# A change to a kernel

A Trainium2 kernel in raw Bass. Each change is traced through the code before it is run; then its result is given, and at the end why.

## The kernel

This version passes the check below. Parts that the changes do not touch are left out, as marked.

~~~python
from contextlib import ExitStack
import numpy as np
import concourse.bass as bass
from concourse import mybir
F32 = mybir.dt.float32
BF16 = mybir.dt.bfloat16
I32 = mybir.dt.int32
ALU = mybir.AluOpType
ACT = mybir.ActivationFunctionType
AX = mybir.AxisListType
B = 16
NIMG, NTXT = 64, 77
# ... lines 13 to 22 left out
PAIR = 2 * T
NPAIR = B // 2
ds = bass.ds
def bcast(ap, axis, shape):
    return ap.unsqueeze(axis).broadcast_to(shape)
class Scope:
# ... lines 29 to 37 left out
    def sb(self, name, shape, dt=F32):
        return self.ctx.enter_context(self.nc.sbuf_tensor(f"{self.tag}_{name}", shape, dt))
# ... lines 40 to 42 left out
    def sems(self, *names):
        return [self.sem(n) for n in names]
class Norm:
    def __init__(self, s, tag, q, w, mean_ps, var_ps, ones, eps, center=True, xc=None, sq=None):
# ... lines 47 to 51 left out
        self.x_ready, self.mean_ready, self.centered, self.squared, self.var_ready, self.logvar, \
            self.rstd_ready, self.normed = s.sems(*(f"{tag}_{x}" for x in (
# ... lines 54 to 87 left out
    def dve(self, nc, dve, v, x, out):
        if self.center:
            dve.wait_ge(self.mean_ready, v)
            nc.vector.tensor_tensor(self.split(self.xc[:, :, :]), self.split(x),
                                    bcast(self.mean_ps, 1, [P, KD, self.q, self.w]),
# ... lines 93 to 95 left out
        nc.vector.tensor_tensor(out, src, bcast(self.rstd[:, :], 1, [P, KD, self.q * self.w]), ALU.mult)\
            .then_inc(self.normed, 1)
class NormAll:
    def __init__(self, s, tag, PS, ones, eps, xc, center=True, view=lambda ap: ap,
                 sq=None, rstd=None):
        self.PS, self.ones, self.eps, self.xc, self.center, self.view = PS, ones, eps, xc, center, view
        self.sq = s.sb(f"{tag}_sq", [P, 2, KD, PAIR]) if sq is None else sq
        self.rstd = s.sb(f"{tag}_rstd", [P, N]) if rstd is None else rstd
        self.start, self.mean_ready, self.centered, self.squared, self.var_ready, self.var_kept, self.logvar, \
            self.rstd_ready, self.entered = s.sems(*(f"{tag}_{x}" for x in (
# ... lines 106 to 139 left out
    def dve(self, nc, dve, x=None):
# ... lines 141 to 144 left out
        if self.center:
            with dve.Fori(0, NPAIR // 2) as ii:
                for o in range(2):
                    dve.wait_ge(self.mean_ready, ii * 2 + (o + 1))
                    nc.vector.tensor_tensor(self.xc(ii * 2 + o), self.view(x(ii * 2 + o)),
                                            self.view(bcast(self.PS[0:P, o, 0:PAIR], 1, [P, KD, PAIR])),
# ... lines 151 to 159 left out
    def scale(self, i):
        return self.view(bcast(self.rstd[:, ds(i * PAIR, PAIR)], 1, [P, KD, PAIR]))
class FeedForward:
    def __init__(self, s, n, PS, bank, w1, b1, w2):
        self.n, self.PS, self.bank, self.w1, self.b1, self.w2 = n, PS, bank, w1, b1, w2
        self.hid = s.sb("ff_hid", [128, FC, n])
        self.in_ready, self.hid_summed, self.hid_ready, self.out_summed = s.sems(
            "ff_in_ready", "ff_hid_summed", "ff_hid_ready", "ff_out_summed")
    def pe(self, nc, pe, v, x):
# ... lines 169 to 181 left out
        mm.then_inc(self.out_summed, 1)
# ... lines 183 to 187 left out
def tokenizer(nc, dr, PS, C, h):
# ... lines 189 to 194 left out
    with ExitStack() as ctx:
# ... lines 196 to 223 left out
        loaded, patch_summed, y1_ready, gained = s.sems(
            "loaded", "patch_summed", "y1_ready", "gained")
        yb_ready, qk_summed, qk_ready, v_summed, v_ready, scored, maxed, shifted, exped, summed, inverted, probs, \
            turned, pT_ready, mixed, oT_ready, projected, x2_ready, h_ready = s.sems(
# ... lines 228 to 301 left out
        def _(act):
            act.wait_ge(loaded, ALL)
            with act.Fori(0, NL) as i:
# ... lines 305 to 310 left out
                act.wait_ge(ff.out_summed, i + 1)
# ... lines 312 to 319 left out
                nc.scalar.activation(pT[:, :, :], PS[0:NIMG, 0:3, :].rearrange("p a (b t) -> p (a b) t", t=NIMG),
                                     ACT.Copy).then_inc(pT_ready, 1)
                act.wait_ge(mixed, i + 1)
                nc.scalar.activation(oT[:, :, :], PS[:, 3, 0:QC * WT].rearrange("p (c t) -> p c t", t=WT),
                                     ACT.Copy).then_inc(oT_ready, 1)
            with act.Fori(0, NL) as i:
                ff.act(nc, act, i + NL)
        @block.vector
        def _(dve):
            dve.wait_ge(loaded, ALL)
            with dve.Fori(0, NL) as i:
                ln.dve(nc, dve, i + 1, emb[:, :, :], emb[:, :, :])
                dve.wait_ge(ln.normed, i + 1)
                for m in range(KD):
                    op = nc.vector.tensor_scalar(xg[:, m, :], emb[:, m, :], vec[:, 1, m:m + 1], vec[:, 2, m:m + 1],
                                                 ALU.mult, ALU.add)
                op.then_inc(gained, 1)
                dve.wait_ge(gained, i + 1)
                for m in range(KD):
                    op = nc.vector.tensor_tensor(
                        ident[:, m, ds(i * NB, NB)].rearrange("p (b t) -> p b t", t=NIMG),
                        xg[:, m, :].rearrange("p (b t) -> p b t", t=NIMG),
                        bcast(pos[:, m, :], 1, [P, NB // NIMG, NIMG]), ALU.add)
                op.then_inc(ff.in_ready, 1)
            with dve.Fori(0, NW) as i:
                dve.wait_ge(y1_ready, NL)
                nc.vector.tensor_copy(yb[:, :, :], y1[:, :, ds(i * WT, WT)]).then_inc(yb_ready, 1)
                for a in range(2):
                    dve.wait_ge(qk_summed, 2 * i + (a + 1))
                    nc.vector.tensor_tensor(qk[:, a, :, :], PS[:, a, 0:QC * WT].rearrange("p (c t) -> p c t", t=WT),
                                            bcast(bqk[:, a, :], 2, [128, QC, WT]), ALU.add).then_inc(qk_ready, 1)
                dve.wait_ge(v_summed, i + 1)
                nc.vector.tensor_tensor(v[:, :, :], PS[0:NIMG, 2:4, 0:QC * 128],
                                        bcast(bv[:, :], 1, [NIMG, 2, QC * 128]), ALU.add).then_inc(v_ready, 1)
                sc = PS[0:NIMG, 4:8, 0:6 * NIMG].rearrange("p j (n t) -> p j n t", t=NIMG)
                dve.wait_ge(scored, i + 1)
                nc.vector.reduce_max(mx[:, :, :], sc, AX.X).then_inc(maxed, 1)
                dve.wait_ge(maxed, i + 1)
                for j in range(4):
                    op = nc.vector.tensor_tensor(sx[:, j, :, :], sc[:, j, :, :], bcast(mx[:, j, :], 2, [NIMG, 6, NIMG]),
                                                 ALU.subtract)
                op.then_inc(shifted, 1)
                dve.wait_ge(exped, i + 1)
                nc.vector.reduce_sum(mx[:, :, :], ex[:, :, :, :], AX.X).then_inc(summed, 1)
                dve.wait_ge(summed, i + 1)
                nc.vector.reciprocal(mx[:, :, :], mx[:, :, :]).then_inc(inverted, 1)
                dve.wait_ge(inverted, i + 1)
                for j in range(4):
                    op = nc.vector.tensor_tensor(ex[:, j, :, :], ex[:, j, :, :], bcast(mx[:, j, :], 2, [NIMG, 6, NIMG]),
                                                 ALU.mult)
                op.then_inc(probs, 1)
                dve.wait_ge(projected, i + 1)
                for m in range(KD):
                    op = nc.vector.scalar_tensor_tensor(
                        out=x2[:, m, ds(i * WT, WT)], in0=PS[0:P, 4, m * WT:(m + 1) * WT], scalar=vec[:, 4, m:m + 1],
                        in1=ident[:, m, ds(i * WT, WT)], op0=ALU.add, op1=ALU.add)
                op.then_inc(x2_ready, 1)
            dve.wait_ge(x2_ready, NW)
            with dve.Fori(0, NL) as i:
                nc.vector.sem_inc(ff.in_ready, 1)
                dve.wait_ge(ff.out_summed, i + NL + 1)
                for m in range(KD):
                    op = nc.vector.scalar_tensor_tensor(
                        out=h4[:, m, ds(i * 8, 8), 0:NIMG],
                        in0=PS[0:P, 4 + m, :].rearrange("p (b t) -> p b t", t=NIMG), scalar=vec[:, 3, m:m + 1],
                        in1=x2[:, m, ds(i * NB, NB)].rearrange("p (b t) -> p b t", t=NIMG), op0=ALU.add, op1=ALU.add)
                op.then_inc(h_ready, 1)
                dve.wait_ge(h_ready, i + 1)
def mamba(nc, dr, PS, C, h):
    L, DI, DS, DC, DR = 4, 384, 16, 4, 12
    CT = DI // 128
    NV = L * NPAIR
    SQ = 4
    UC = DS // SQ
    NU = CT * UC
    UW = SQ * PAIR
    RB = 3
    BC = 2 * DS
    HALF = CT * T
    NT = CT * DC
# ... lines 400 to 405 stand in the diff
        winx = s.sb("winx", [P, KD, DI])
        winz = s.sb("winz", [P, KD, DI])
        wcv = s.sb("wcv", [128, NT, 128])
        wx = s.sb("wx", [128, CT, R])
        wdt = s.sb("wdt", [R + 1, DI])
        rows = nc.dram_tensor("ssm_rows", (2, BC, PAIR), F32, kind="Internal").ap()
        wout = s.sb("wout", [128, CT, D])
        cmat = s.sb("cmat", [P, KD, D])
        nvec = s.sb("nvec", [P, (L + 1) * 2 * KD])
        fvec = s.sb("fvec", [P, 2, KD])
        vecs = s.sb("vecs", [128, L + 1, VW])
        dsk = s.sb("dsk", [128, (L + 1) * CT])
        vc = [s.sb(f"vc{p}", [128, VW]) for p in range(2)]
        hn = s.sb("hn", [P, KD, PAIR])
        sq = s.sb("sq", [P, 2, KD, T])
        rstd = s.sb("rstd", [P, 2, T])
        xs = [s.sb(f"xs{p}", [128, CT, PAIR]) for p in range(2)]
        sz = [s.sb(f"sz{p}", [128, CT, PAIR]) for p in range(2)]
        dt = [s.sb(f"dt{p}", [128, CT, PAIR]) for p in range(2)]
        xr = s.sb("xr", [128, CT, PAIR])
        us = s.sb("us", [128, CT, PAIR])
        gt = [s.sb(f"gt{p}", [128, CT, PAIR]) for p in range(2)]
        bb = s.sb("bb", [128, DS, PAIR])
        cb = [s.sb(f"cb{p}", [128, DS, PAIR]) for p in range(2)]
        sp = s.sb("sp", [128, CT, PAIR])
        bcf = s.sb("bcf", [R + 1, PAIR])
# ... lines 432 to 437 stand in the diff
        assert 2 * UW + PAIR <= 5 * 512
        both = PS[:, 5:7, 0:HALF]
        y = PS[:, 7, 0:PAIR]
        halves = lambda ap: ap.rearrange("p c t -> p (c t)").rearrange("p (a t) -> p a t", a=2)
        banks = PS[:, 5:7, :].rearrange("p a b -> p (a b)")
        def batches(c):
            ap = banks[:, 0:1024].rearrange("p (a b) -> p a b", b=512)
            if c == 1:
                return banks[:, 2 * T:2 * T + 2 * (512 - 2 * T)].rearrange("p (a t) -> p a t", a=2)[:, :, 0:T]
            return ap[:, c // 2, c // 2 * T:c // 2 * T + PAIR].rearrange("p (a t) -> p a t", a=2)
        loaded, wl_x, wl_cv, wl_z, wl_low, wl_dt, wl_out, zeroed, first_ready, a_exp, a_ready, vc_ready = s.sems(
            "loaded", "wl_x", "wl_cv", "wl_z", "wl_low", "wl_dt", "wl_out", "zeroed", "first_ready", "a_exp", "a_ready",
            "vc_ready")
        centered, squared, varred, logv, rstd_ready, scaled, hn_ready = s.sems(
            "centered", "squared", "varred", "logv", "rstd_ready", "scaled", "hn_ready")
        xin_summed, xr_ready, conv_summed, x_kept, z_summed, sz_ready, xs_ready, low_summed, low_ready, dt_summed, sp_abs, \
            sp_exp, sp_ready, dt_ready, us_ready, restart, rows_stored, u_copied = s.sems(
                "xin_summed", "xr_ready", "conv_summed", "x_kept", "z_summed", "sz_ready", "xs_ready", "low_summed",
                "low_ready", "dt_summed", "sp_abs", "sp_exp", "sp_ready", "dt_ready", "us_ready", "restart",
# ... lines 457 to 464 stand in the diff
        first, last = (NormAll(s, tag, PS, C.ones, C.eps5, pairs(res),
                               sq=da[2][0:P, :].rearrange("p (o k t) -> p o k t", o=2, k=KD),
                               rstd=cb[1][0:P, 0:NPAIR, :].rearrange("p a t -> p (a t)")) for tag in ("first", "last"))
        smalls = [(fvec[:, :, :], "ssm_fvec"), (nvec[:, :], "ssm_nvec"), (vecs[:, :, :], "ssm_vecs"),
                  (dsk[:, :], "ssm_dsk"), (cmat[:, :, :], "center")]
        NS = 16 * len(smalls)
        layer = lambda n: n // NPAIR
        cols = lambda n: ds((n % NPAIR) * PAIR, PAIR)
        block = ctx.enter_context(nc.Block())
        @block.sync
        def _(sync):
            for dst, name in smalls:
                sync.dma_start(dst, dr[name]).then_inc(loaded, 16)
            def matrices(l):
                if l:
                    sync.wait_ge(xin_summed, NPAIR * l)
                sync.dma_start(winx[:, :, :], dr["ssm_winx"][l]).then_inc(wl_x, 16)
                if l:
                    sync.wait_ge(conv_summed, NPAIR * l)
                sync.dma_start(wcv[:, :, :], dr["ssm_wcv"][l]).then_inc(wl_cv, 16)
                if l:
                    sync.wait_ge(z_summed, NPAIR * l)
                sync.dma_start(winz[:, :, :], dr["ssm_winz"][l]).then_inc(wl_z, 16)
                if l:
                    sync.wait_ge(low_summed, NPAIR * l)
                sync.dma_start(wx[:, :, :], dr["ssm_wx"][l]).then_inc(wl_low, 16)
                if l:
                    sync.wait_ge(dt_summed, NPAIR * l)
                sync.dma_start(wdt[BC:R + 1, :], dr["ssm_wdt"][l]).then_inc(wl_dt, 16)
            def tables(n, p, hot=True):
                sync.wait_ge(low_ready, n + 1)
                sync.dma_start(rows[p], bcf[0:BC, :]).then_inc(rows_stored, 16)
                sync.wait_ge(rows_stored, n * 16 + 16)
                if hot:
                    sync.wait_ge(weighted, n * NU - 9)
                for q in range(UC):
                    src = rows[p, DS + q * SQ:DS + (q + 1) * SQ].rearrange("a t -> (a t)").partition_broadcast(128)
                    sync.dma_start(cb[p][:, q * SQ:(q + 1) * SQ, :].rearrange("p a t -> p (a t)"), src)\
# ... lines 503 to 509 stand in the diff
            matrices(0)
            sync.dma_start(wout[:, :, :], dr["ssm_wout"][0]).then_inc(wl_out, 16)
            tables(0, 0, False)
            for l in range(L):
                n0 = NPAIR * l
                if l:
                    tables(n0, 0)
                    sync.wait_ge(out_summed, n0 + 1)
                    sync.dma_start(wout[:, :, :], dr["ssm_wout"][l]).then_inc(wl_out, 16)
                tables(n0 + 1, 1)
                with sync.Fori(0, NPAIR // 2 - 1) as tt:
                    for p in range(2):
                        tables(tt * 2 + (n0 + 2 + p), p)
                if l + 1 < L:
                    matrices(l + 1)
                else:
                    for sem in (wl_x, wl_cv, wl_z, wl_low, wl_dt):
                        sync.wait_ge(sem, 16 * L)
                        nc.sync.sem_inc(sem, 16)
            tables(NV, 0)
            sync.wait_ge(loaded, NS)
            sync.wait_ge(wl_out, 16 * L + 16)
            for q in range(UC):
                sync.wait_ge(c_loaded[q], 16 * NV + 16)
                sync.wait_ge(b_loaded[q], 16 * NV + 16)
        @block.tensor
        def _(pe):
            def center(m, hot=True):
                if hot:
                    pe.wait_ge(res_ready, m - 1)
                for b in range(2):
                    for o in range(KD):
                        for k in range(KD):
                            mm = nc.tensor.matmul(PS[0:P, 5 + b, o * T:(o + 1) * T], cmat[:, k, o * P:(o + 1) * P],
                                                  res[:, k, ds((m % NPAIR) * PAIR + b * T, T)],
                                                  start=k == 0, stop=k == KD - 1)
                mm.then_inc(centered, 1)
            def variance(m):
                pe.wait_ge(squared, m + 1)
                for b in range(2):
                    for k in range(KD):
                        mm = nc.tensor.matmul(PS[0:P, 5 + b, PAIR:PAIR + T], C.ones[:, :], sq[:, b, k, :],
                                              start=k == 0, stop=k == KD - 1)
                mm.then_inc(varred, 1)
            def project(dst, w, p_done):
                for c, t0, t1 in ((0, 0, PAIR), (1, 0, T), (1, T, PAIR), (2, 0, PAIR)):
                    at = c * PAIR + t0
                    for k in range(KD):
                        mm = nc.tensor.matmul(PS[:, 5 + at // HALF, at % HALF:at % HALF + t1 - t0],
                                              w[:, k, c * 128:(c + 1) * 128], hn[:, k, t0:t1],
                                              start=k == 0, stop=k == KD - 1)
                mm.then_inc(p_done, 1)
            def x_proj(n):
                pe.wait_ge(hn_ready, n + 1)
                pe.wait_ge(wl_x, layer(n) * 16 + 16)
                project(both, winx, xin_summed)
            def convolve(n):
                pe.wait_ge(wl_cv, layer(n) * 16 + 16)
                pe.wait_ge(xr_ready, n + 1)
                for c, b0, b1 in ((0, 0, 2), (1, 0, 1), (1, 1, 2), (2, 0, 2)):
                    at = (c * 2 + b0) * T
                    dst = PS[:, 5 + at // HALF, at % HALF:at % HALF + (b1 - b0) * T].rearrange("p (b t) -> p b t", t=T)
                    src = xr[:, c, b0 * T:b1 * T].rearrange("p (b t) -> p b t", t=T)
                    for back in range(DC):
                        mm = nc.tensor.matmul(dst[:, :, back:T], wcv[:, c * DC + DC - 1 - back, :],
                                              src[:, :, 0:T - back], start=back == 0, stop=back == DC - 1)
                mm.then_inc(conv_summed, 1)
            def z_proj(n):
                pe.wait_ge(wl_z, layer(n) * 16 + 16)
                pe.wait_ge(x_kept, n + 1)
                project(both, winz, z_summed)
            def low_rank(n, p):
                pe.wait_ge(wl_low, layer(n) * 16 + 16)
                pe.wait_ge(xs_ready, n + 1)
                pe.wait_ge(sz_ready, n + 1)
                for c in range(CT):
                    mm = nc.tensor.matmul(PS[0:R, 5, 0:PAIR], wx[:, c, :], xs[p][:, c, :], start=c == 0,
                                          stop=c == CT - 1)
                mm.then_inc(low_summed, 1)
            def steps(n):
# ... lines 590 to 597 left out
            def reduce(v, u):
                q, c = u % UC, u // UC
                pe.wait_ge(weighted, v * NU + (u + 4))
                if q == 0:
                    pe.wait_ge(y_taken, v * CT + (c + 4))
                for i in range(SQ):
                    mm = nc.tensor.matmul(y, C.ident[:, :], hc[u % RB][:, i * PAIR:(i + 1) * PAIR],
                                          start=q == 0 and i == 0, stop=q == UC - 1 and i == SQ - 1)
                mm.then_inc(reduced, 1)
            def out_proj(v, p, hot=True):
                pe.wait_ge(gated, v * CT + (CT + 1))
# ... lines 609 to 615 left out
                mm.then_inc(out_summed, 1)
# ... lines 617 to 621 left out
            nc.tensor.matmul(y, C.ident[:, :], hc[0][:, 0:PAIR], start=True, stop=False).then_inc(reduced, 1)
# ... lines 623 to 632 left out
            def tile(v, p):
                n, o = v + 1, 1 - p
                for u in range(NU):
                    if u < 2:
                        reduce(v - 1, NU - 2 + u)
# ... lines 638 to 658 left out
            reduce(NV - 1, NU - 2)
            reduce(NV - 1, NU - 1)
            pe.wait_ge(scaled, NV + 2)
            out_proj(NV, 1, False)
            pe.wait_ge(res_ready, NV + 1)
            last.pe(nc, pe, lambda k, i: res[:, k, ds(i * PAIR, PAIR)])
        @block.scalar
        def _(act):
# ... lines 667 to 692 left out
            def convolved(n, p, hot=True):
                act.wait_ge(conv_summed, n + 1)
                if hot:
                    act.wait_ge(y_taken, n * CT + 1)
# ... lines 697 to 700 left out
            def silu(n, p, hot=True):
# ... lines 702 to 704 left out
                if hot:
                    act.wait_ge(gated, n * CT + 1)
                nc.scalar.activation(halves(sz[p][:, :, :]), both, ACT.Silu).then_inc(sz_ready, 1)
                nc.scalar.preload_act_table_set(LOG_EXP)
            def low_copy(n, hot=True):
                act.wait_ge(low_summed, n + 1)
                if hot:
                    act.wait_ge(rows_stored, n * 16)
                nc.scalar.activation(bcf[0:R, :], PS[0:R, 5, 0:PAIR], ACT.Copy).then_inc(low_ready, 1)
            def softplus(n, hot=True):
                act.wait_ge(dt_summed, n + 1)
                if hot:
                    act.wait_ge(dt_ready, n)
                nc.scalar.activation(halves(sp[:, :, :]), both, ACT.Abs).then_inc(sp_abs, 1)
                act.wait_ge(sp_abs, n + 1)
                nc.scalar.activation(sp[:, :, :], sp[:, :, :], ACT.Exp, scale=-1.0).then_inc(sp_exp, 1)
                act.wait_ge(sp_exp, n + 1)
                nc.scalar.activation(sp[:, :, :], sp[:, :, :], ACT.Ln, bias=1.0).then_inc(sp_ready, 1)
            def decay(v, p, u):
                c, q = u // UC, u % UC
                if u == 0:
                    act.wait_ge(restart, v + 1)
                act.wait_ge(scanned, v * NU + (u + 1))
                for i in range(SQ):
                    at = CT + c * DS + q * SQ + i
                    op = nc.scalar.activation(da[u % RB][:, i * PAIR:(i + 1) * PAIR], dt[p][:, c, :], ACT.Exp,
                                              scale=vc[p][:, at:at + 1])
                op.then_inc(da_ready, 1)
            nc.scalar.preload_act_table_set(LOG_EXP)
            first.act(nc, act)
            act.wait_ge(loaded, NS)
            act.wait_ge(zeroed, 7)
            am = vecs[:, :, CT:VW]
            nc.scalar.activation(am, am, ACT.Exp).then_inc(a_exp, 1)
            act.wait_ge(a_ready, 1)
            vectors(0, 0)
            square(0)
            deviation(0)
            affine(0)
            keep_x(0)
            convolved(0, 0, False)
            silu(0, 0, False)
            low_copy(0, False)
            softplus(0, False)
            square(1)
            deviation(1)
            affine(1)
            decay(0, 0, 0)
            decay(0, 0, 1)
            vectors(1, 1)
            def tile(v, p):
                n, o = v + 1, 1 - p
                for u in range(NU):
                    if u + 2 < NU:
                        decay(v, p, u + 2)
                    else:
                        decay(n, o, u + 2 - NU)
                    if u == 1:
                        keep_x(n)
                    elif u == 2:
                        convolved(n, o)
                    elif u == 3:
                        silu(n, o)
                    elif u == 4:
                        low_copy(n)
                    elif u == 5:
                        softplus(n)
                    elif u == 9:
                        square(v + 2)
                    elif u == 10:
                        deviation(v + 2)
                    elif u == 11:
                        vectors(v + 2, p)
                        affine(v + 2)
            with act.Fori(0, NV // 2) as vv:
                for p in range(2):
                    tile(vv * 2 + p, p)
            act.wait_ge(res_ready, NV + 1)
            last.act(nc, act)
        @block.gpsimd
        def _(pool):
            def products(n, p, hot=True):
# ... lines 787 to 792 stand in the diff
                pool.memset(dt[p][:, :, :].rearrange("p c (b t) -> p (c b) t", t=T)[:, :, 0:1], RESTART)\
                    .then_inc(restart, 1)
            def gate(v, p, c):
                pool.wait_ge(y_taken, v * CT + (c + 5))
                nc.gpsimd.tensor_tensor(gt[p][:, c, :], gt[p][:, c, :], sz[p][:, c, :], ALU.mult).then_inc(gated, 1)
            def weigh(v, p, u):
                c, q = u // UC, u % UC
                pool.wait_ge(scanned, v * NU + (u + 4))
                pool.wait_ge(reduced, v * NU + (u + 1))
                if c == 0:
                    pool.wait_ge(c_loaded[q], v * 16 + 16)
# ... lines 804 to 818 stand in the diff
                        gate(v, p, 0)
                    elif u == 7:
                        products(n, o)
                    elif u == 10:
                        gate(v, p, 1)
                    weigh(v, p, u)
            with pool.Fori(0, NV // 2) as vv:
                for p in range(2):
                    tile(vv * 2 + p, p)
            gate(NV - 1, 1, CT - 1)
        @block.vector
        def _(dve):
            def scale(m, hot=True):
                dve.wait_ge(rstd_ready, m + 1)
                if hot:
                    dve.wait_ge(z_summed, m)
                nc.vector.tensor_tensor(hn[:, :, :].rearrange("p k (b t) -> p b k t", t=T),
                                        PS[0:P, 5:7, 0:PAIR].rearrange("p b (k t) -> p b k t", t=T),
                                        bcast(rstd[:, :, :], 2, [P, 2, KD, T]), ALU.mult).then_inc(scaled, 1)
            def step_sizes(n, p):
                dve.wait_ge(sp_ready, n + 1)
                nc.vector.scalar_tensor_tensor(out=halves(dt[p][:, :, :]), in0=both, scalar=0.0,
                                               in1=halves(sp[:, :, :]), op0=ALU.max, op1=ALU.add)\
                    .then_inc(dt_ready, 1)
            def copy_u(v, c, hot=True):
# ... lines 844 to 865 stand in the diff
                nc.vector.scalar_tensor_tensor(out=gt[p][:, c, :], in0=xs[p][:, c, :],
                                               scalar=dsk[:, ds(layer(v + NPAIR) * CT + c, 1)], in1=y,
                                               op0=ALU.mult, op1=ALU.add).then_inc(y_taken, 1)
            def residual(v):
                dve.wait_ge(out_summed, v + 1)
                at = res[:, :, cols(v + (NPAIR - 1))]
                nc.vector.tensor_tensor(at, at, PS[0:P, 5:7, 0:PAIR], ALU.add).then_inc(res_ready, 1)
            nc.vector.sem_inc(scanned, 3)
            nc.vector.sem_inc(weighted, 3)
            nc.vector.sem_inc(y_taken, 3)
            nc.vector.sem_inc(gated, 3)
            nc.vector.sem_inc(wl_out, 16)
            nc.vector.memset(bcf[BC:R + 1, :], 1.0).then_inc(zeroed, 1)
            first.dve(nc, dve, pairs(h))
            with dve.Fori(0, NPAIR) as i:
                nc.vector.tensor_tensor(first.xc(i), first.xc(i), first.scale(i), ALU.mult).then_inc(first_ready, 1)
            dve.wait_ge(loaded, NS)
            dve.wait_ge(a_exp, 1)
            am = vecs[:, :, CT:VW]
            nc.vector.tensor_scalar(am, am, -1.0, -2e-18, ALU.mult, ALU.min).then_inc(a_ready, 1)
            scale(0, False)
# ... lines 887 to 901 stand in the diff
                        copy_u(v, 1)
                    elif u == 5:
                        finish(v, p, 0)
                    elif u == 6:
                        step_sizes(n, o)
                        copy_u(v, 2)
                    elif u == 8:
                        residual(v)
                    elif u == 9:
                        finish(v, p, 1)
                    elif u == 10:
                        copy_u(n, 0)
                    elif u == 11:
                        scale(v + 2)
            with dve.Fori(0, NV // 2) as vv:
                for p in range(2):
                    tile(vv * 2 + p, p)
            finish(NV - 1, 1, CT - 1)
            residual(NV)
            dve.wait_ge(loaded, NS)
            last.dve(nc, dve, pairs(res))
            with dve.Fori(0, NPAIR) as i:
                nc.vector.tensor_tensor(last.xc(i), last.xc(i), last.scale(i), ALU.mult).then_inc(last_scaled, 1)
                dve.wait_ge(last_scaled, i + 1)
                for m in range(KD):
                    op = nc.vector.tensor_scalar(res[:, m, ds(i * PAIR, PAIR)], res[:, m, ds(i * PAIR, PAIR)],
                                                 fvec[:, 0, m:m + 1], fvec[:, 1, m:m + 1], ALU.mult, ALU.add)
                op.then_inc(final_ready, 1)
                dve.wait_ge(final_ready, i + 1)
                nc.vector.tensor_tensor(pairs(h)(i), pairs(h)(i), last.xc(i), ALU.add).then_inc(h_ready, 1)
            dve.wait_ge(h_ready, NPAIR)
def experts(nc, dr, PS, C, h):
    E = 8
    G = E + 1
    TW = 94
    NT = N // TW
    NTILE = N // PAIR
    HT = (E * D + FF) // 128
    NPR = HT // 2
    HI = 64
    NSLOT = 3 * E // 2 + 1
    HOME = [4, 5, 7, 6, 4]
    with ExitStack() as ctx:
        s = Scope(nc, ctx, "moe")
        gate_rows = nc.dram_tensor("moe_gate_rows", (G, N), F32, kind="Internal").ap()
        cm = s.sb("cm", [P, KD, 256])
        sums = s.sb("sums", [128, 128])
        wra = s.sb("wra", [128, G])
        wrb = s.sb("wrb", [HI, G])
        sgb = s.sb("sgb", [TW, 1])
        rank = s.sb("rank", [TW, E])
        gb = s.sb("gb", [128, 2, NSLOT, PAIR])
        wg = s.sb("wg", [128, HT * 128])
        wu = s.sb("wu", [128, HT * 128])
        wb = s.sb("wb", [128, HT * 128])
        wda = s.sb("wda", [128, HT, 128])
        wdb = s.sb("wdb", [128, HT, HI])
        xa = s.sb("xa", [128, N])
        xb = s.sb("xb", [128, N])
        sqa = s.sb("sqa", [128, 2, PAIR])
        sqb = s.sb("sqb", [HI, 2, PAIR])
        rstd = s.sb("rstd", [128, 2, PAIR])
        eps = s.sb("eps", [128, 1])
        pr = s.sb("pr", [TW, NT, E])
        pr2 = s.sb("pr2", [TW, NT, E])
        c1 = s.sb("c1", [TW, NT, E])
        c2 = s.sb("c2", [TW, NT, E])
        m1 = s.sb("m1", [TW, NT])
        m2 = s.sb("m2", [TW, NT])
        mm_ = s.sb("mm_", [TW, NT])
        al = s.sb("al", [TW, NT])
        gates = s.sb("gates", [TW, NT, G])
        gT = s.sb("gT", [G, N])
        sg = s.sb("sg", [128, 3, PAIR])
        gu = s.sb("gu", [128, 4, PAIR])
        hid = s.sb("hid", [128, 4, PAIR])
        first, small, loaded, blank, centered, squared, varred, logvar, rstd_ready, x_ready, routed, shifted, exped, \
            step, al_in, al_exp, gates_ready, turned, gT_ready, gate_summed, up_summed, silu_ready, gu_ready, \
            gT_stored, hid_ready, down_done, half_added, h_ready = s.sems(
                "first", "small", "loaded", "blank", "centered", "squared", "varred", "logvar", "rstd_ready", "x_ready",
# ... lines 982 to 984 left out
        gb_loaded = s.sems(*(f"gb_loaded{b}{half}" for b in range(2) for half in range(2)))
# ... lines 986 to 1137 left out
        def _(dve):
# ... lines 1139 to 1153 left out
            rk = bcast(rank[:, :], 1, sh)
            lg = PS[0:TW, 6, 0:NT * G].rearrange("p (t g) -> p t g", g=G)
            link(V.reduce_max(m1[:, :], lg[:, :, 0:E], AX.X))
            V.tensor_tensor(pr[:, :, :], lg[:, :, 0:E], bcast(m1[:, :], 2, sh), ALU.subtract).then_inc(shifted, 1)
# ... lines 1158 to 1161 left out
            link(V.tensor_tensor(pr[:, :, :], pr[:, :, :], bcast(m1[:, :], 2, sh), ALU.mult))
            link(V.reduce_max(m1[:, :], pr[:, :, :], AX.X))
            link(V.tensor_tensor(c1[:, :, :], pr[:, :, :], bcast(m1[:, :], 2, sh), ALU.is_equal))
            link(V.tensor_tensor(c1[:, :, :], c1[:, :, :], rk, ALU.mult))
            link(V.reduce_max(mm_[:, :], c1[:, :, :], AX.X))
            link(V.tensor_tensor(c1[:, :, :], c1[:, :, :], bcast(mm_[:, :], 2, sh), ALU.is_equal))
# ... lines 1168 to 1170 left out
            link(V.tensor_tensor(c2[:, :, :], pr2[:, :, :], bcast(m2[:, :], 2, sh), ALU.is_equal))
            link(V.tensor_tensor(c2[:, :, :], c2[:, :, :], rk, ALU.mult))
            link(V.reduce_max(mm_[:, :], c2[:, :, :], AX.X))
            link(V.tensor_tensor(c2[:, :, :], c2[:, :, :], bcast(mm_[:, :], 2, sh), ALU.is_equal))
# ... lines 1175 to 1184 left out
            link(V.tensor_tensor(c1[:, :, :], c1[:, :, :], bcast(m1[:, :], 2, sh), ALU.mult))
            link(V.tensor_tensor(c2[:, :, :], c2[:, :, :], bcast(m2[:, :], 2, sh), ALU.mult))
            V.tensor_tensor(gates[:, :, 0:E], c1[:, :, :], c2[:, :, :], ALU.add).then_inc(gates_ready, 1)
            def gated(H):
# ... lines 1189 to 1194 left out
            def weighted(H):
# ... lines 1196 to 1215 left out
            for R in range(NTILE * NPR):
                gated(2 * R)
                gated(2 * R + 1)
                weighted(2 * R)
                weighted(2 * R + 1)
# ... lines 1221 to 1224 left out
class SoftPass:
    def __init__(self, s, tag, PS, bank, ident, pick, same):
        self.PS, self.bank, self.ident, self.pick, self.same = PS, bank, ident, pick, same
# ... lines 1228 to 1231 left out
        self.scored, self.maxed, self.shifted, self.qa_ready, self.turned, self.e_ready, self.entered = s.sems(*(
# ... lines 1233 to 1246 left out
    def dve_max(self, nc, dve, b, part):
# ... lines 1248 to 1256 left out
        nc.vector.tensor_tensor(self.mr[:, :, :], bcast(self.mt[:, :], 2, [128, QC, 13]),
                                bcast(self.pick[:, :], 1, [128, QC, 13]), ALU.mult).then_inc(self.maxed, 1)
# ... lines 1259 to 1295 left out
def attention(nc, dr, PS, C, h):
# ... lines 1297 to 1302 left out
    with ExitStack() as ctx:
# ... lines 1304 to 1348 left out
        loaded, padded, xn_ready, cur_ready, q_summed, q_ready, k_summed, k_ready, vk_summed, vk_ready, \
            vr_summed, vr_ready, z_summed, logged, inv_ready, rows_stored, entered, pool_entered = s.sems(
# ... lines 1351 to 1353 left out
        rb_loaded = s.sems("rb_loaded0", "rb_loaded1")
        q_held, k_held, v_held, wvt_ready, sums_ready, ratio, differed, acc_ready, w_summed, qs_ready, mixed, ob_ready, \
            z_spread, z_logged, rz_ready, on_ready, projected, h_ready = s.sems(
# ... lines 1357 to 1375 left out
        def _(sp):
            for dst, name in loads:
                sp.dma_start(dst, dr[name]).then_inc(loaded, 16)
            def body(i, p, on_):
# ... lines 1380 to 1385 left out
                for g in range(2):
                    if "V" in on_:
                        sp.wait_ge(ratio, i * HALVES + (6 * g + 6))
                    for j in range(4):
                        for sign in range(2):
                            r0 = j * 32 + g * 16 + sign * 8
                            src = bcast(rows[1 - p, r0:r0 + 8], 1, [8, DH, QC * T])
# ... lines 1393 to 1398 left out
        def _(pe):
# ... lines 1400 to 1455 left out
            def body(i, p, on_):
                o = 1 - p
                A, H, S, V, VT = "A" in on_, "H" in on_, "S" in on_, "V" in on_, "VT" in on_
# ... lines 1459 to 1531 left out
        def _(act):
# ... lines 1533 to 1547 left out
            def body(i, p, on_):
                o = 1 - p
                A, H, S, V, VT = "A" in on_, "H" in on_, "S" in on_, "V" in on_, "VT" in on_
# ... lines 1551 to 1600 left out
        def _(pool):
# ... lines 1602 to 1633 left out
            def tilted(i, p, k, hot):
# ... lines 1635 to 1640 left out
                def pair(jp):
                    n0 = 4 * c + 2 * jp
                    nc.gpsimd.tensor_tensor(
                        wvt[kb][:, 2 * jp:2 * jp + 2, :, :, :].rearrange("p j s e d -> p j (s e) d"),
                        bcast(tilt[p][:, n0:n0 + 2, g, :, :].rearrange("p n s e -> p n (s e)"), 3, [128, 2, DH, DH]),
                        bcast(v[p][:, n0:n0 + 2, :], 2, [128, 2, DH, DH]), ALU.mult).then_inc(wvt_ready, 1)
                pair(0)
                nc.gpsimd.tensor_tensor(
                    wvtr[kb][:, :, :, :].rearrange("p s e d -> p (s e) d"),
                    bcast(tiltr[p][:, c, g, :, :].rearrange("p s e -> p (s e)"), 2, [128, DH, DH]),
                    bcast(vr[p][:, c, :], 1, [128, DH, DH]), ALU.mult).then_inc(wvt_ready, 1)
# ... lines 1652 to 1665 left out
        def _(dve):
# ... lines 1667 to 1692 left out
            def body(i, p, on_):
                o = 1 - p
                A, H, S, V, VT = "A" in on_, "H" in on_, "S" in on_, "V" in on_, "VT" in on_
                m, n, b = i + 1, i + 2, i - 1
                for u in range(24):
                    work = (i - 1, 11) if u == 0 and VT else (i, u // 2 - 1) if u and u % 2 == 0 and V else None
                    if S and u == 4:
                        dve.wait_ge(w_summed, b + 1)
                        dve.wait_ge(q_held, b + 1)
                        V_.tensor_tensor(qs[:, :, :], qh[o][:, :, :], bcast(PS[:, 6, 0:QC], 2, [128, QC, KW]), ALU.mult)\
# ... lines 1703 to 1736 left out
def switch(nc, dr, PS, C, h, out):
# ... lines 1738 to 1747 left out
    with ExitStack() as ctx:
# ... lines 1749 to 1800 left out
        first, small, eps_ready, wr_ready, centered, wrc_ready, turned, copied, seen, mv_ready, logged, rooted, routed, \
            scaled, shifted, exped, affine_ready, affined, weighted, based, marked, step, oh_ready, counted, \
            kept_ready, ranked, sorted_, blank, emptied, scattered, ob_ready, pre_stored, xt_turned, xT_ready, \
            up_summed, hid_ready, down_summed, y_ready = s.sems(
                "first", "small", "eps_ready", "wr_ready", "centered", "wrc_ready", "turned", "copied", "seen",
                "mv_ready", "logged", "rooted", "routed", "scaled", "shifted", "exped", "affine_ready", "affined",
                "weighted", "based", "marked", "step", "oh_ready", "counted", "kept_ready", "ranked", "sorted", "blank",
                "emptied", "scattered", "ob_ready", "pre_stored", "xt_turned", "xT_ready", "up_summed", "hid_ready",
                "down_summed", "y_ready")
        wloaded = s.sems(*(f"wloaded{b}" for b in range(U)))
        xloaded = s.sems(*(f"xloaded{b}" for b in range(U)))
        ystored = s.sems("ystored0", "ystored1")
# ... lines 1813 to 1975 left out
        def _(pool):
# ... lines 1977 to 1982 left out
            for t in range(NT):
                pool.wait_ge(affined, t + 1)
                nc.gpsimd.tensor_tensor(rows[:, t, 0:D], rows[:, t, 0:D], lnwb[:, :], ALU.mult).then_inc(weighted, 1)
# ... lines 1986 to 1989 left out
            pool.wait_ge(weighted, NT)
# ... lines 1991 to 2004 left out
        def _(dve):
# ... lines 2006 to 2029 left out
            link(V.tensor_tensor(lg[:, :, :], PS[0:TW, 6, 0:NT * E].rearrange("p (t e) -> p t e", e=E),
                                 bcast(scale[:, :], 2, sh), ALU.mult))
            link(V.reduce_max(m1[:, :], lg[:, :, :], AX.X))
            V.tensor_tensor(lg[:, :, :], lg[:, :, :], bcast(m1[:, :], 2, sh), ALU.subtract).then_inc(shifted, 1)
# ... lines 2034 to 2041 left out
            link(V.tensor_tensor(lg[:, :, :], lg[:, :, :], bcast(m1[:, :], 2, sh), ALU.mult))
            link(V.reduce_max(m1[:, :], lg[:, :, :], AX.X))
            link(V.tensor_tensor(oh[:, :, :], lg[:, :, :], bcast(m1[:, :], 2, sh), ALU.is_equal))
            link(V.tensor_tensor(oh[:, :, :], oh[:, :, :], bcast(rank[:, :], 1, sh), ALU.mult))
            link(V.reduce_max(m2[:, :], oh[:, :, :], AX.X))
            V.tensor_tensor(oh[:, :, :], oh[:, :, :], bcast(m2[:, :], 2, sh), ALU.is_equal).then_inc(oh_ready, 1)
# ... lines 2048 to 2058 left out
            link(V.tensor_tensor_scan(out=fl(sofar[:, :, :]), data0=fl(carry[:, :, :]), data1=fl(totals[:, :, :]),
                                      initial=0.0, op0=ALU.mult, op1=ALU.add))
            link(V.tensor_tensor(full[:, :, :], bcast(sofar[:, :, NT - 1], 2, [TW, E, ET]),
                                 bcast(filled[:, :], 1, [TW, E, ET]), ALU.is_gt))
            link(V.reduce_sum(ntiles[:, :], full[:, :, :], AX.X))
            link(V.tensor_tensor_scan(out=tiles_to[:, :], data0=carry[:, 0, 1:1 + E], data1=ntiles[:, :],
# ... lines 2065 to 2068 left out
            link(V.tensor_tensor(sofar[:, :, :], sofar[:, :, :], bcast(base[:, :], 2, [TW, E, NT]), ALU.add))
# ... lines 2070 to 2078 left out
            link(V.tensor_tensor(passed[:, :, :], bcast(tiles_to[0:1, :], 1, [1, TILES, E]),
                                 bcast(tile_no[:, :], 2, [1, TILES, E]), ALU.is_le))
# ... lines 2081 to 2084 left out
            for t in range(NT):
                dve.wait_ge(weighted, t + 1)
# ... lines 2087 to 2105 left out
        PS = ctx.enter_context(nc.psum_tensor("PS", [128, 8, 512], F32))
# ... lines 2107 to 2123 left out
def layouts(i):
# ... lines 2125 to 2207 left out
    before = ((at[:, None] <= at[None]) & (at[:, None] // T == at[None] // T)).astype(np.float32)
    o["sw_upto"] = np.stack([before[x * 94:(x + 1) * 94, y * 94:(y + 1) * 94] for x, y in
# ... lines 2210 to 2229 left out
~~~

## The check

Each version is built for the chip and then run in the instruction-level simulator with its race detector on. The run must end, and the outputs must be finite and agree with the reference within bounds. A version can fail by a data race, a semaphore race, a deadlock, NaN or inf, wrong values, a read of memory that it has not written, or a refusal by the build. The simulator fills memory that was never written with NaN and refuses most reads of bytes that still belong to an earlier tile. The race detector takes semaphore waits and drains, with what follows from them, as order. Queue order serves between TensorE's matmuls and transposes, except in the row-tile case below; on another engine it does not order a compute instruction's write after an earlier compute instruction's read, whatever the distance. It also counts as data races, when nothing orders them, two engines on one PSUM bank and 32-partition quadrant, reads included; two matmuls from different row tiles of one tiling mode into one bank and quadrant; and two Pool instructions in which different Q7 cores both read or both write the same 16 partitions, the cores being counted from each operand's start partition. A wait on an engine's compute instruction covers its earlier compute instructions. Most reads of SBUF or PSUM bytes last written under another tensor's name are refused, padding included.

## Change 1, to the kernel above

~~~diff
--- before.py
+++ after.py
@@ -400,6 +400,10 @@
     VW = CT + CT * DS
     R = BC + DR
     RESTART = 1e20
+    ASIDE = (1, 4, 7)
+    MINE = [u for u in range(NU) if u not in ASIDE]
+    ND, NA = len(MINE), len(ASIDE)
+    before = lambda u: sum(x < u for x in MINE)
     with ExitStack() as ctx:
         s = Scope(nc, ctx, "ssm")
         res = s.sb("res", [P, KD, N])
@@ -432,6 +436,7 @@
         da = [s.sb(f"da{b}", [128, UW]) for b in range(RB)]
         hs = [s.sb(f"hs{b}", [128, UW]) for b in range(RB)]
         hc = [s.sb(f"hc{b}", [128, UW]) for b in range(RB)]
+        ui = s.sb("ui", [128, UW])
         flat = PS[:, :, :].rearrange("p a b -> p (a b)")
         dbx = [flat[:, n * UW:(n + 1) * UW] for n in range(2)]
         u_ps = flat[:, 2 * UW:2 * UW + PAIR]
@@ -457,8 +462,9 @@
                 "rows_stored", "u_copied")
         b_loaded = s.sems(*(f"b_loaded{q}" for q in range(UC)))
         c_loaded = s.sems(*(f"c_loaded{q}" for q in range(UC)))
-        injected, da_ready, scanned, weighted, reduced, y_taken, gated, out_summed, res_ready = s.sems(
-            "injected", "da_ready", "scanned", "weighted", "reduced", "y_taken", "gated", "out_summed", "res_ready")
+        injected, put_aside, da_ready, scanned, weighted, reduced, y_taken, gated, out_summed, res_ready = s.sems(
+            "injected", "put_aside", "da_ready", "scanned", "weighted", "reduced", "y_taken", "gated", "out_summed",
+            "res_ready")
         entered = s.sems("act_entered", "pool_entered")
         final_ready, last_scaled, h_ready = s.sems("final_ready", "last_scaled", "h_ready")
         pairs = lambda ap: lambda i: ap[:, :, ds(i * PAIR, PAIR)]
@@ -503,7 +509,7 @@
                         .then_inc(c_loaded[q], 16)
                 for q in range(UC):
                     if hot:
-                        sync.wait_ge(injected, n * NU + (q - 3))
+                        sync.wait_ge(injected, n * ND + (before(2 * UC + q) + 1 - ND))
                     src = rows[p, q * SQ:(q + 1) * SQ].rearrange("a t -> (a t)").partition_broadcast(128)
                     sync.dma_start(bb[:, q * SQ:(q + 1) * SQ, :].rearrange("p a t -> p (a t)"), src)\
                         .then_inc(b_loaded[q], 16)
@@ -787,6 +793,7 @@
                 pool.wait_ge(dt_ready, n + 1)
                 if hot:
                     pool.wait_ge(u_copied, n * CT)
+                    pool.wait_ge(put_aside, n * NA)
                 nc.gpsimd.tensor_tensor(us[:, :, :], dt[p][:, :, :], xs[p][:, :, :], ALU.mult).then_inc(us_ready, 1)
                 pool.wait_ge(us_ready, n + 1)
                 nc.gpsimd.sem_inc(entered[1], 1)
@@ -804,15 +811,27 @@
                 nc.gpsimd.tensor_tensor(hc[u % RB][:, :], hs[u % RB][:, :],
                                         cb[p][:, SQ * q:SQ * q + SQ, :].rearrange("p a t -> p (a t)"),
                                         ALU.mult).then_inc(weighted, 1)
+            def aside(v, u):
+                q = u % UC
+                pool.wait_ge(us_ready, v + 1)
+                pool.wait_ge(b_loaded[q], v * 16 + 16)
+                nc.gpsimd.tensor_tensor(ui[:, :].rearrange("p (a t) -> p a t", t=PAIR),
+                                        bcast(us[:, u // UC, :], 1, [128, SQ, PAIR]),
+                                        bb[:, q * SQ:(q + 1) * SQ, :], ALU.mult).then_inc(put_aside, 1)
             for b in range(RB):
                 pool.memset(hc[b][:, :], 0.0).then_inc(zeroed, 1)
             pool.memset(xs[1][:, :, :], 0.0).then_inc(zeroed, 1)
             pool.memset(sz[1][:, :, :], 0.0).then_inc(zeroed, 1)
             pool.memset(gt[1][:, :, :], 0.0).then_inc(zeroed, 1)
             products(0, 0, False)
+            aside(0, ASIDE[0])
             def tile(v, p):
                 n, o = v + 1, 1 - p
                 for u in range(NU):
+                    if u + 2 in ASIDE:
+                        aside(v, u + 2)
+                    elif u == NU - 1:
+                        aside(n, ASIDE[0])
                     if u == 2:
                         gate(v - 1, o, CT - 1)
                     elif u == 6:
@@ -844,22 +863,25 @@
                 if c == 0:
                     dve.wait_ge(us_ready, v + 1)
                 if hot:
-                    dve.wait_ge(injected, v * NU + c * UC)
+                    dve.wait_ge(injected, v * ND + before(c * UC))
                 nc.vector.tensor_copy(u_ps, us[:, c, :]).then_inc(u_copied, 1)
-            def inject(v, u):
+            def inject(v, p, u):
                 c, q = u // UC, u % UC
-                if q == 0:
+                if u == min(x for x in MINE if x // UC == c):
                     dve.wait_ge(u_copied, v * CT + (c + 1))
                 if c == 0:
                     dve.wait_ge(b_loaded[q], v * 16 + 16)
-                nc.vector.tensor_tensor(dbx[u % 2].rearrange("p (a t) -> p a t", t=PAIR),
+                nc.vector.tensor_tensor(dbx[(p * ND + before(u)) % 2].rearrange("p (a t) -> p a t", t=PAIR),
                                         bcast(u_ps, 1, [128, SQ, PAIR]), bb[:, q * SQ:(q + 1) * SQ, :], ALU.mult)\
                     .then_inc(injected, 1)
-            def scan(v, u):
+            def scan(v, p, u):
                 dve.wait_ge(da_ready, v * NU + (u + 1))
                 dve.wait_ge(weighted, v * NU + (u + 1))
-                dve.wait_ge(injected, v * NU + (u + 1))
-                nc.vector.tensor_tensor_scan(out=hs[u % RB][:, :], data0=da[u % RB][:, :], data1=dbx[u % 2],
+                if u in ASIDE:
+                    dve.wait_ge(put_aside, v * NA + (ASIDE.index(u) + 1))
+                else:
+                    dve.wait_ge(injected, v * ND + (before(u) + 1))
+                nc.vector.tensor_tensor_scan(out=hs[u % RB][:, :], data0=da[u % RB][:, :], data1=ui[:, :] if u in ASIDE else dbx[(p * ND + before(u)) % 2],
                                              initial=0.0, op0=ALU.mult, op1=ALU.add).then_inc(scanned, 1)
             def finish(v, p, c):
                 dve.wait_ge(reduced, v * NU + (c * UC + UC + 3))
@@ -887,15 +909,15 @@
             step_sizes(0, 0)
             scale(1)
             copy_u(0, 0, False)
-            inject(0, 0)
+            inject(0, 0, 0)
             def tile(v, p):
                 n, o = v + 1, 1 - p
                 for u in range(NU):
-                    scan(v, u)
-                    if u + 1 < NU:
-                        inject(v, u + 1)
-                    else:
-                        inject(n, 0)
+                    scan(v, p, u)
+                    if u + 1 == NU:
+                        inject(n, o, 0)
+                    elif u + 1 in MINE:
+                        inject(v, p, u + 1)
                     if u == 1:
                         finish(v - 1, o, CT - 1)
                     elif u == 2:
~~~

### Trace

1. Hunks in order.
 - Constants: ASIDE=(1,4,7), MINE, ND, NA, `before`.
 - New SBUF tensor `ui` [128, UW].
 - New semaphore `put_aside`.
 - Sync's wait before the `bb` reload is recounted in `injected` units of ND.
 - Pool `products` gains a wait on `put_aside`.
 - New Pool `aside` writes `ui` from `us` and `bb`. It is called once before the loop, then in `tile` at u=2, 5 and 11.
 - DVE `copy_u`, `inject` and `scan` take new counts, a new `dbx` parity and `ui` as a scan source.
 - DVE `tile` skips `inject` for 1, 4 and 7.

2. Numbers. CT=3, SQ=4, UC=4, so NU=12. MINE = 0,2,3,5,6,8,9,10,11, so ND=9 and NA=3. With T=141, PAIR=282 and UW=1128 floats (4512 bytes). `before` at 4, 8, 9, 10, 11 gives 3, 5, 6, 7, 8.

3. Space. Per partition, `ssm` holds:
 - res 18048, winx and winz 6144, wcv 6144, wx 528, wdt 1536, wout 2304, cmat 1536
 - the small vectors and vc 1584
 - hn, sq and rstd 5640
 - xs, sz, dt and gt 27072
 - xr, us and sp 10152
 - bb 18048, cb 36096, bcf 1128
 - da, hs and hc 40608

 This sums to 176568, and `ui` makes it 181080. `h`, with KD*N floats, adds 18048, giving 199128. About 13.7 KB remains below about 212,800 for the constants in `C`, whose allocation is not printed. The printed constants (a ones matrix and an identity) take about 1 KB.

4. Legality. `aside` on Pool reads `us` and `bb` and writes `ui`, all SBUF. The Trainium skill's PSUM page bars GpSimd from PSUM, and `u_ps` is avoided by reading `us`. The broadcast `[128, SQ, PAIR]` matches both `bb[:, q*4:q*4+4, :]` and `ui`. The scan with `ui` has two SBUF inputs, `da` and `ui`, both from partition 0. All the Pool operands start at partition 0 too, so core assignments agree.

5. Does each scan read the right `ui`? `put_aside` increments run (0,1), (0,4), (0,7), (1,1) and so on. Scan (v,4) waits for 3v+2, which is exactly the increment of aside(v,4); (v,1) waits 3v+1, and (v,7) waits 3v+3. The read after write is closed on every tile.

6. Can Pool overwrite the single `ui` while a scan reads it? `scanned` starts at 3. aside(v,4) is issued at u=2, after weigh(v,1), whose wait is `scanned >= 12v+5`, so scan(v,1) has finished. aside(v,7) at u=5 follows weigh(v,4), whose wait 12v+8 covers scan(v,4). aside(n,1) at u=11 follows weigh(v,10), which covers scan 7. The earlier `ui` write is ordered through the scan's own `put_aside` wait. One buffer suffices.

7. `us`: products(n) at u=7 rewrites it. By then the `put_aside` count is 1+3v+2 = 3n, which is what `pool.wait_ge(put_aside, n * NA)` asks. DVE's reads are covered by `u_copied` n*3. aside(n,1) waits `us_ready` n+1 before reading the new values. Both directions hold.

8. `bb` reload by sync. The thresholds are 9n-3, 9n-2, 9n-1 and 9n for q=0..3. In tile n-1 these mean injects 8, 9, 10 and 11, the last DVE user of each q. What of the Pool readers? The q=1 reader is aside 1: DVE waited its `put_aside` in scan 1, issued before inject 9. The q=0 reader is aside 4: scan 4's wait precedes inject 8. The q=3 reader is aside 7: scan 7's wait precedes inject 11. Every Pool read is ordered before the DMA.

9. DVE no longer waits on `b_loaded[1]` directly, since inject(v,1) is gone and inject(v,5) has c=1. Could inject 5 read `bb` before the load? scan(v,1) waits `put_aside`, and aside(v,1) had waited `b_loaded[1] >= 16v+16`. The order passes through Pool, and inject 5 stands behind scan 1 in program order.

10. `dbx` parity: (p*9+before(u))%2. Tile p=0 runs indices 0..8, ending on buffer 0. Tile p=1 runs 9..17, from buffer 1 to buffer 1, and the next p=0 tile starts on 0. The sequence alternates, and inject(n, o, 0) uses the new tile's parity, as its scan does.

11. Is the DVE write into `dbx` ordered after the earlier scan's read, which queue order alone does not give? scan(v,1), 4 and 7 lack an `injected` wait, so these points need care.
 - inject 2 writes the buffer read by scan(v-1,11). scan(v,0) waited for inject(v,0), issued after that scan.
 - inject 3 reuses scan 0's buffer. scan 2 waited for inject 2, issued after scans 0 and 1.
 - inject 5 reuses scan 2's. scan 3 waited for inject 3, issued after scan 2.
 - inject 6 reuses scan 3's. scan 5 waited for inject 5.
 - inject 8 reuses scan 5's. scan 6 waited for inject 6, issued after scan 5.
 - inject 9 reuses scan 6's. scan 8 waited for inject 8.

 From 9 to 11 the old pattern runs, and inject(n,0) follows scan 11's wait on inject 11. A wait on an instruction covers its earlier ones, so all are ordered.

12. `u_ps`. copy_u(v,1) runs at u=2 after inject 3 and waits 9v+3: injects 0, 2, 3. copy_u(v,2) at u=6 waits 9v+5: adding 5 and 6. copy_u(n,0) at u=10 waits 9n, after inject 11. First readers are 0, 5 and 8 through the `min(...)` test, with `u_copied` waits 3v+1, 3v+2 and 3v+3. No reader precedes its copy.

13. Deadlock? At Pool u=11, aside(n,1) needs `b_loaded[1]` for n, hence inject(v,9), hence scan 8, which needs only weigh(v,5). The preceding `cb` loads need weighted 12n-9, that is tile v-1 finished, and low_copy(n) at ACT u=4. DVE can run to scan(n,1), which needs aside(n,1) and weigh(v,10), both ahead of the block. At a layer change, sync's `out_summed` n0+1 wait comes after tables(n0,0). Pool u=2 needs scan 1 only, and scan 4 needs aside 4. No cycle appears.

14. Ends. aside(0,1) follows products(0). aside(NV,1) at the last u=11 uses us_ready NV+1 and tables(NV,0), both present; the following gate's `gated` is waited by PE. DVE's final residual covers its old PSUM accesses before `last` starts. Lines 590-597, 623-632 and 638-658 are unprinted, so whether PE there counts `injected` cannot be read.

15. Values: the product is the same fp32 `us` times `bb`, taken before `bb` is replaced. The restart column is written to `dt`, not `us`, so `us` is unaffected.

16. Weighing. The riskiest new access is the reuse of single-buffered `ui`, closed by `pool.wait_ge(scanned, v * NU + (u + 4))` in the preceding weigh. Next is the Pool read of `bb` against the DMA, closed by scan's `put_aside` wait ahead of the counted inject. No fault was found; a pass is expected.

Verdict before the run: it passes the check (chance of passing: 91 in 100).

### Result

The version passed the check. It also gave the right result on a Trainium2 chip.

## Why change 1 passed

A near version failed with a data race:

~~~text
RaceCondition: Single-core race (core 0)
WRITE(PS) without proper synchronization with prior op READ(PS) which is DVE instruction #185, but this WRITE is only synchronized with DVE instructions through #184.
Prior Instruction I-2748 : DVE TensorScalarPtr wait:S[ssm_injected]>=R[DVE_tmp_2745] out=[dt.float32@ssm_hs0_set:[[1128, 128], [1, 1128]]] in=[dt.float32@ssm_da0_set:[[1128, 128], [1, 1128]], 0, dt.float32@PS_set:[[4096, 128], [1, 1128]]] op0=AluOpType.mult reverse0=False op1=AluOpType.add reverse1=False apply_transpose=False is_tensor_scalar_addr=False is_scalar_tensor_tensor=True is_tensor_tensor_scan=True negate_second_output=False  update:S[ssm_scanned]++1
[cut]
~~~

From that version to this one:

~~~diff
--- before.py
+++ after.py
@@ -866,5 +866,5 @@
                     dve.wait_ge(injected, v * ND + before(c * UC))
                 nc.vector.tensor_copy(u_ps, us[:, c, :]).then_inc(u_copied, 1)
-            def inject(v, u):
+            def inject(v, p, u):
                 c, q = u // UC, u % UC
                 if u == min(x for x in MINE if x // UC == c):
@@ -872,8 +872,8 @@
                 if c == 0:
                     dve.wait_ge(b_loaded[q], v * 16 + 16)
-                nc.vector.tensor_tensor(dbx[u % 2].rearrange("p (a t) -> p a t", t=PAIR),
+                nc.vector.tensor_tensor(dbx[(p * ND + before(u)) % 2].rearrange("p (a t) -> p a t", t=PAIR),
                                         bcast(u_ps, 1, [128, SQ, PAIR]), bb[:, q * SQ:(q + 1) * SQ, :], ALU.mult)\
                     .then_inc(injected, 1)
-            def scan(v, u):
+            def scan(v, p, u):
                 dve.wait_ge(da_ready, v * NU + (u + 1))
                 dve.wait_ge(weighted, v * NU + (u + 1))
@@ -882,5 +882,5 @@
                 else:
                     dve.wait_ge(injected, v * ND + (before(u) + 1))
-                nc.vector.tensor_tensor_scan(out=hs[u % RB][:, :], data0=da[u % RB][:, :], data1=ui[:, :] if u in ASIDE else dbx[u % 2],
+                nc.vector.tensor_tensor_scan(out=hs[u % RB][:, :], data0=da[u % RB][:, :], data1=ui[:, :] if u in ASIDE else dbx[(p * ND + before(u)) % 2],
                                              initial=0.0, op0=ALU.mult, op1=ALU.add).then_inc(scanned, 1)
             def finish(v, p, c):
@@ -910,13 +910,13 @@
             scale(1)
             copy_u(0, 0, False)
-            inject(0, 0)
+            inject(0, 0, 0)
             def tile(v, p):
                 n, o = v + 1, 1 - p
                 for u in range(NU):
-                    scan(v, u)
+                    scan(v, p, u)
                     if u + 1 == NU:
-                        inject(n, 0)
+                        inject(n, o, 0)
                     elif u + 1 in MINE:
-                        inject(v, u + 1)
+                        inject(v, p, u + 1)
                     if u == 1:
                         finish(v - 1, o, CT - 1)
~~~

The delicate place is reuse of the two `dbx` halves once `inject` skips units 1, 4 and 7. The rule, stated by the check, is that DVE queue order does not order a write after an earlier read. A DVE wait or an explicit drain must cover the scan that read the half.

`dbx[(p * ND + before(u)) % 2]` keeps strict alternation, including from tile to tile, since ND is 9 and `p` supplies the offset. Inject 2 then takes the half last read by scan 11 of the previous tile. Scan 0's wait on inject 0, which is issued after that scan, covers it. Inject 3 reuses scan 0's half only after scan 2 has waited for inject 2.

The near version kept `dbx[u % 2]`. Its halves run 0,0,1,1,0,0,1,0,1, so inject 2 writes the half that scan 0 has just read. Between them scan 1 waits for `put_aside`, and nothing covers scan 0. The message fits: the prior read is a scan over 1128 floats of PS that waits on `injected`, DVE #185, with cover only through #184. The pair is likely scan 0 and inject 2, as the writer is not named. Before the change, each scan's `injected` wait on every unit gave the cover.

The trace in hindsight. The forecast was right. Steps 10 and 11 decided it; all six reuse cases recount correctly against the code.

Two statements in step 13 are false. "Pool u=2 needs scan 1 only": `weigh(v, 2)` waits for `scanned` 12v+6, with 3 preset, so it needs scan 2. "both ahead of the block": `aside(n,1)` is itself the blocked instruction. The chain it waits on needs scan 8, whose `weighted` 12v+9 less the preset 3 means `weigh(v, 5)`, so no cycle follows.

Step 3 rested on unprinted sizes of `C` and on dimensions such as D; step 14 left the unprinted PE lines open. The pass settles the space and deadlock doubts for the build and simulator, and the chip run gave the right result.

To carry over. When some units of an alternating DVE buffer move to another engine, recount which half each remaining write takes, and find for each the DVE wait that covers that half's last reader; parity by the old unit number can put two uses of one half side by side.
